# Inverse-softmax-sum broadcast: the DMA that spreads each head's inverses from DRAM into SBUF moves from the sync queue to the scalar queue

A Trainium2 kernel in raw Bass, reviewed for correctness before it was run.

## The reference

~~~python
import numpy as np
import jax
import jax.numpy as jnp
def _softmax(x, axis=-1):
    return jax.nn.softmax(x, axis=axis)
def _gelu(x):
    return jax.nn.gelu(x, approximate=True)
def _silu(x):
    return jax.nn.silu(x)
def _sigmoid(x):
    return jax.nn.sigmoid(x)
def _layernorm(x, axis=-1, eps=1e-05):
    m = jnp.mean(x, axis=axis, keepdims=True)
    v = jnp.var(x, axis=axis, keepdims=True)
    return (x - m) / jnp.sqrt(v + eps)
def _scatter_add(tgt, idx, src, axis=0):
    return tgt.at[idx].add(src)
def _segment_sum(src, seg, n):
    return jax.ops.segment_sum(src, seg, n)
kernel_name = 'mk_seq_postln_d1_jaxref_r4_b59cee'
def setup_inputs(seed: int=0):
    np.random.seed(seed)
    _w = jnp.asarray
    def _L0_attn_setup():
        import jax, jax.numpy as jnp
        import numpy as np
        IN_FEATURES = 512
        HEAD_NUM = 64
        D = IN_FEATURES // HEAD_NUM
        SCALE = float(np.sqrt(D))
        key = jax.random.key(seed)
        ks = jax.random.split(key, 9)
        F = IN_FEATURES
        x = jax.random.normal(ks[0], (4, 256, F), dtype=jnp.float32)
        w = lambda k: jax.random.normal(k, (F, F), dtype=jnp.float32) * 0.02
        b = lambda k: jax.random.normal(k, (F,), dtype=jnp.float32) * 0.01
        return {'x': x, 'Wq': w(ks[1]), 'bq': b(ks[2]), 'Wk': w(ks[3]), 'bk': b(ks[4]), 'Wv': w(ks[5]), 'bv': b(ks[6]), 'Wo': w(ks[7]), 'bo': b(ks[8])}
    _L0_attn_in = _L0_attn_setup()
    def _L0_ffn_setup():
        import jax, jax.numpy as jnp
        import numpy as np
        TOPK = 6
        CAP = 256
        ROUTE_SCALE = 1.0
        key = jax.random.key(seed)
        k = jax.random.split(key, 6)
        B, T, C = (2, 512, 512)
        E, H, HS = (64, 64, 128)
        std = 0.01
        return {'x': jax.random.normal(k[0], (B, T, C), jnp.float32), 'w_gate': jax.random.normal(k[1], (C, E), jnp.float32) * std, 'w_shared_up': jax.random.normal(k[2], (C, 2 * HS), jnp.float32) * std, 'w_shared_down': jax.random.normal(k[3], (HS, C), jnp.float32) * std, 'w_up': jax.random.normal(k[4], (E, C, 2 * H), jnp.float32) * std, 'w_down': jax.random.normal(k[5], (E, H, C), jnp.float32) * std}
    _L0_ffn_in = _L0_ffn_setup()
    _d = {'L0_attn_x': _L0_attn_in['x'], 'L0_attn_Wq': _L0_attn_in['Wq'], 'L0_attn_bq': _L0_attn_in['bq'], 'L0_attn_Wk': _L0_attn_in['Wk'], 'L0_attn_bk': _L0_attn_in['bk'], 'L0_attn_Wv': _L0_attn_in['Wv'], 'L0_attn_bv': _L0_attn_in['bv'], 'L0_attn_Wo': _L0_attn_in['Wo'], 'L0_attn_bo': _L0_attn_in['bo'], 'L0_ffn_w_gate': _L0_ffn_in['w_gate'], 'L0_ffn_w_shared_up': _L0_ffn_in['w_shared_up'], 'L0_ffn_w_shared_down': _L0_ffn_in['w_shared_down'], 'L0_ffn_w_up': _L0_ffn_in['w_up'], 'L0_ffn_w_down': _L0_ffn_in['w_down']}
    _x0 = _d['L0_attn_x']
    _d['L0_attn_x'] = jax.random.normal(jax.random.fold_in(jax.random.key(seed), 1), (1, 2048, 512), dtype=_x0.dtype)
    del _x0
    return _d
def reference(L0_attn_x, L0_attn_Wq, L0_attn_bq, L0_attn_Wk, L0_attn_bk, L0_attn_Wv, L0_attn_bv, L0_attn_Wo, L0_attn_bo, L0_ffn_w_gate, L0_ffn_w_shared_up, L0_ffn_w_shared_down, L0_ffn_w_up, L0_ffn_w_down):
    def _L0_attn_ref(x, Wq, bq, Wk, bk, Wv, bv, Wo, bo):
        import jax, jax.numpy as jnp
        import numpy as np
        IN_FEATURES = 512
        HEAD_NUM = 64
        D = IN_FEATURES // HEAD_NUM
        SCALE = float(np.sqrt(D))
        B, S, F = x.shape
        d = D
        h = F // d
        q = x @ Wq + bq
        k = x @ Wk + bk
        v = x @ Wv + bv
        def to_heads(t):
            return t.reshape(B, S, d, h).transpose(0, 2, 1, 3)
        q, k, v = (to_heads(q), to_heads(k), to_heads(v))
        scores = jnp.einsum('bdsh,bdth->bdst', q, k) / SCALE
        weights = jax.nn.softmax(scores, axis=-1)
        feats = jnp.einsum('bdst,bdth->bdsh', weights, v)
        feats = feats.transpose(0, 2, 1, 3).reshape(B, S, F)
        return feats @ Wo + bo
    def _L0_ffn_ref(x, w_gate, w_shared_up, w_shared_down, w_up, w_down):
        import jax, jax.numpy as jnp
        import numpy as np
        TOPK = 6
        CAP = 256
        ROUTE_SCALE = 1.0
        B, T, C = x.shape
        E = w_gate.shape[1]
        x_flat = x.reshape(-1, C)
        N = x_flat.shape[0]
        su = x_flat @ w_shared_up
        y_s, g_s = jnp.split(su, 2, axis=-1)
        shared = jax.nn.silu(g_s) * y_s @ w_shared_down
        scores = jax.nn.sigmoid(x_flat @ w_gate)
        _, topk_idx = jax.lax.top_k(scores, TOPK)
        w = jnp.take_along_axis(scores, topk_idx, axis=-1)
        w = w / w.sum(-1, keepdims=True) * ROUTE_SCALE
        flat_e = topk_idx.reshape(-1)
        oh = jax.nn.one_hot(flat_e, E, dtype=jnp.int32)
        pos = jnp.take_along_axis(jnp.cumsum(oh, axis=0), flat_e[:, None], axis=1)[:, 0] - 1
        valid = pos < CAP
        pos_c = jnp.where(valid, pos, CAP - 1)
        token_ids = jnp.repeat(jnp.arange(N), TOPK)
        x_disp = jnp.zeros((E, CAP, C), x.dtype).at[flat_e, pos].set(x_flat[token_ids], mode='drop')
        up = jnp.einsum('ecd,edh->ech', x_disp, w_up)
        g_r, v_r = jnp.split(up, 2, axis=-1)
        h_r = jax.nn.silu(g_r) * v_r
        out_r = jnp.einsum('ech,ehd->ecd', h_r, w_down)
        y_ts = out_r[flat_e, pos_c]
        y_ts = jnp.where(valid[:, None], y_ts, 0.0)
        routed = (y_ts.reshape(N, TOPK, C) * w[:, :, None]).sum(axis=1)
        return (shared + routed).reshape(B, T, C)
    x = L0_attn_x
    x = _layernorm(x + _L0_attn_ref(x, L0_attn_Wq, L0_attn_bq, L0_attn_Wk, L0_attn_bk, L0_attn_Wv, L0_attn_bv, L0_attn_Wo, L0_attn_bo), axis=-1)
    x = _layernorm(x + _L0_ffn_ref(x, L0_ffn_w_gate, L0_ffn_w_shared_up, L0_ffn_w_shared_down, L0_ffn_w_up, L0_ffn_w_down), axis=-1)
    return x
_drawn_inputs = setup_inputs
def setup_inputs(seed=0):
    import zlib
    import numpy as np
    out = dict(_drawn_inputs(seed))
    spreads = {}
    factors = {'L0_attn_Wq': 8.0,
     'L0_attn_bq': 8.0,
     'L0_attn_Wk': 8.0,
     'L0_attn_bk': 8.0,
     'L0_attn_Wv': 7.693,
     'L0_attn_bv': 8.0,
     'L0_attn_Wo': 6.288,
     'L0_attn_bo': 5.907,
     'L0_ffn_w_gate': 8.0,
     'L0_ffn_w_shared_up': 8.0,
     'L0_ffn_w_shared_down': 8.0,
     'L0_ffn_w_up': 8.0,
     'L0_ffn_w_down': 8.0}
    for name, (base, spread) in spreads.items():
        noise = np.random.default_rng([zlib.crc32(name.encode()), seed]).standard_normal(out[name].shape)
        drawn = base * np.exp(spread * noise) if base else spread * noise
        out[name] = jnp.asarray(drawn.astype(out[name].dtype))
    for name, factor in factors.items():
        out[name] = (out[name] * factor).astype(out[name].dtype)
    return out
~~~

## The kernel before

This version passed the check below.

Parts that the change does not touch are left out, as marked.

~~~python
from contextlib import ExitStack
import numpy as np
import concourse.bass as bass
from concourse import mybir
F32 = mybir.dt.float32
F32R = mybir.dt.float32r
BF16 = mybir.dt.bfloat16
U32 = mybir.dt.uint32
ALU = mybir.AluOpType
ACT = mybir.ActivationFunctionType
AX = mybir.AxisListType
P = 128
BANK = 512
def ticks():
    now = [0]
    def to(n):
        while now[0] < n:
            now[0] += 1
            yield
    return to
def side_step(jobs):
    for job in jobs[:]:
        if next(job, "over") == "over":
            jobs.remove(job)
def build(nc, x, x_t, Wq, bq, Wk, bk, Wv, bv, Wo, bo, w_gate, w_sup, w_sdown, w_up, w_down, out):
    _, T, C = x.shape
    D = 64
    H = C // D
    SCALE = float(np.sqrt(8.0))
    E = w_gate.shape[2]
    HE = w_down.shape[1]
    HS = w_sdown.shape[0]
    KC = C // P
    TOPK, CAP, EPS = 6, 256, 1e-5
    NT = T // P
    QC = 256
    QT = QC // P
    NCH = T // QC
    HALF = T // 2
    KT4 = T // P // 4
    SKIP = 1 << 17
    WITH = C + TOPK
    CODE_E, CODE_0 = 1 << 14, 1 << 21
    ZW = WITH // 7
    ctx = ExitStack()
    with ctx:
        def sb(name, shape, dt=F32, stack=ctx):
            return stack.enter_context(nc.sbuf_tensor(name, shape, dt))
        def sem(name):
            return ctx.enter_context(nc.semaphore(name))
        def hbm(name, shape, dt=F32):
            return nc.dram_tensor(name, shape, dt).ap()
# ... lines 53 to 56 left out
        zero_hbm = hbm("zero_hbm", (P, 2 * WITH))
        inv_hbm = hbm("inv_hbm", (2, P, QT))
        slots = [ctx.enter_context(nc.psum_tensor(f"slot{i}", [P, 2 * BANK], F32)) for i in range(3)]
        pv_acc = ctx.enter_context(nc.psum_tensor("pv_acc", [P, BANK], F32))
        misc = ctx.enter_context(nc.psum_tensor("misc", [P, BANK], F32))
# ... lines 62 to 138 left out
        feats.append(sb("feats1", [P, H // 2, QC], F32, att))
        inv_all = [sb(f"inv_all{i}", [P, QC], F32, att) for i in range(2)]
        resid += [sb(f"resid{i}", [P, WITH], F32, att) for i in range(QT, 2 * QT)]
        att.close()
        NB, NY, NU, DEFER = 8, 4, 4, 3
# ... lines 144 to 170 left out
        NP, ND = 13 + DEFER, 6
# ... lines 172 to 179 left out
        LATE_ROWS = (0, 1, 3)
        NG, BY_PE = 7, 3
# ... lines 182 to 210 left out
        d_moved, d_feats, d_st, d_st_late = (sem(f"dma_{n}") for n in ("moved", "feats", "x1_store", "x1_store_late"))
        d_inv, d_spread, g_scaled = sem("dma_inverse_store"), sem("dma_inverse_spread"), sem("pool_scaled")
        d_scat = [sem(f"dma_scatter{j}") for j in range(2)]
        d_resid = [sem(f"dma_resid{j}") for j in range(QT)]
        SH = NT // 2 - DEFER
        NI = SH + E
# ... lines 217 to 226 left out
        STEPS, LAG = 4, 6
        LAST = NCH * H * STEPS
        NS = NT // 2
        V_LATE = 2
# ... lines 231 to 236 left out
        LEAD = 3
# ... lines 238 to 242 left out
        takes += [("q", n) for n in range(8)] + [("v", g) for g in range(NS - V_LATE)]
        for s in range(LAST + LAG):
            takes += ([("turn", s - LAG)] if s >= LAG else []) + ([("scores", s)] if s < LAST else [])
            takes += [("v", NS - V_LATE + s)] if s < V_LATE else []
        for n in range(-LEAD, NI + 1):
# ... lines 248 to 256 left out
        def wait_bank(e, take, bank):
# ... lines 258 to 260 left out
            if kind == "k":
                e.wait_ge(v_klo, 2 * n + 2)
            elif kind == "q":
                e.wait_ge(v_qlo, n + 1)
            elif kind == "v":
                e.wait_ge(v_vadd, n + 1)
            elif kind == "scores":
                e.wait_ge(v_min, n + 1)
            elif kind == "turn" and bank == 0:
                e.wait_ge(v_lo, lo_count(n, 0))
            elif kind == "turn" and n % 2:
                e.wait_ge(a_copy, n // 2 + 1)
            elif kind == "turn":
                e.wait_ge(v_lo, lo_count(n, 1))
            elif kind == "flip":
                e.wait_ge(v_rlo, n + 1)
            elif kind == "up":
                e.wait_ge(v_hid, n + 1)
            elif n < SH or n >= NI:
                e.wait_ge(v_base, n + 1 if n < SH else n - E + 1)
            else:
# ... lines 282 to 293 left out
        def hid_free(e, n):
            if n >= NI:
                e.wait_ge(p_down, max(NI, n - 1))
            elif n >= SH:
                pair = (n - SH) // 2
                e.wait_ge(p_down, SH - 1 + SH % 2 if pair == 0 else SH + 2 * (pair - 1))
            elif n >= 2:
                e.wait_ge(p_down, n - 1)
        def y_free(e, n):
# ... lines 303 to 317 left out
        NZ, Z_EARLY = T * TOPK // (2 * P), 39
        bv_all = wo_sb[:, 0, :]
        AHEAD, K_ROUTE, END = NB - 1, 16, NCH - 1
# ... lines 321 to 333 left out
        def attention_over(e):
            e.wait_ge(p_scores, LAST)
            e.wait_ge(p_pv, LAST)
        def head_out(e, m):
            if m % 2:
                e.wait_ge(d_feats, 16 * (m // 2 + 1))
            else:
                e.wait_ge(g_scaled, m + 1)
        def feats_of(c):
            return feats[c % 2]
# ... lines 344 to 368 left out
        def rows_free(e, b, g):
            if g >= NB:
                e.wait_ge(p_flip, SH + g - NB + 1)
                e.wait_ge(v_rowat, 2 * ((g - NB) // 2) + 1)
            elif b < SH - 1 or b == NS - 1:
                e.wait_ge(p_flip, min(b + 1, SH))
                e.wait_ge(v_base, min(b + 1, SH))
            else:
                attention_over(e)
        def load_rows(e, n):
            b = rows_of_item(n)
            if n >= NI:
# ... lines 381 to 383 left out
                e.dma_start(rows[b][:, :, 0:C], x1_rows[group_of(n)]).then_inc(d_r[b], 16)
            elif n >= SH:
                rows_free(e, b, n - SH)
                if n < SH + NB:
                    for j in range(2):
                        e.wait_ge(d_scat[j], 16 * TOPK * NCH)
                e.dma_start(rows[b][:, :, :], disp_rows[n - SH]).then_inc(d_r[b], 16)
            else:
# ... lines 392 to 396 left out
        def load_up(e, pair):
            b = pair % NP
            if pair >= NP:
                for g in (2 * (pair - NP), 2 * (pair - NP) + 1):
                    e.wait_ge(a_uphi, g + 1)
                    low_made(e, g)
            elif pair >= NB // 2:
                attention_over(e)
                if pair == 10:
                    head_out(e, NCH * H - 1)
                if 11 <= pair < 13:
                    e.wait_ge(p_proj, 2 * NCH)
                    for j in range(2):
                        e.wait_ge(d_scat[j], 16 * TOPK * END)
                    e.wait_ge(d_st, 16 * (NT - 4))
                    e.wait_ge(d_st_late, 32)
                if pair == 12:
                    for j in range(2):
                        e.wait_ge(v_route[j], K_ROUTE * NCH)
            elif pair == NB // 2 - 1:
                e.wait_ge(v_route[1], K_ROUTE * END + 9)
            else:
                head_used(e, H - 1)
            e.dma_start(up_pairs[b][:, :, :, :], w_up[pair]).then_inc(d_up[b], 16)
        def load_down(e, pair):
            b = pair % ND
            if pair < ND:
                attention_over(e)
                if pair >= NB // 2:
                    head_out(e, NCH * H - 1)
            else:
                e.wait_ge(p_down, y_pair(SH + 2 * (pair - ND)))
            e.dma_start(down_w[b][:, :], w_down[2 * pair:2 * pair + 2].rearrange("g h n -> (g h) n")).then_inc(d_down[b], 16)
        LAST_TILE, BESIDE, PIECES = NT - 1, NT - 4, 3
        FINAL = [range(t, t + 2) for t in range(0, BESIDE, 2)] + [range(t, t + 1) for t in range(BESIDE, NT)]
# ... lines 432 to 447 left out
        def sync(e):
# ... lines 449 to 462 left out
            load_w(KC)
            e.dma_start(bv_all, bv.partition_broadcast(P)).then_inc(d_bv, 16)
            load_w(KC + 1)
            e.dma_start(wg_sb[:, :, :], w_gate[:, :, :]).then_inc(d_once, 16)
            e.dma_start(bo_all[:, :], bo.partition_broadcast(P)).then_inc(d_once, 16)
            e.wait_ge(g_const, 5)
            def zero_disp(pieces):
                for g in pieces:
                    e.dma_start(disp_pieces[g], zero_hbm).then_inc(d_zero, 16)
            e.dma_start(zero_hbm.rearrange("p (u n) -> p u n", n=ZW), zeros[:, :].unsqueeze(1).to_broadcast(
                [P, 2 * WITH // ZW, ZW])).then_inc(d_fill, 16)
            e.wait_ge(d_fill, 16)
            zero_disp(range(0, 16))
            for n in range(8):
                pair, g = divmod(n, 2)
                e.wait_ge(v_qlo, n + 1)
                for part, src in ((0, q_hi[g]), (1, q_lo[g])):
                    e.dma_start(q_hbm[pair, part, :, g * 2 * BANK:(g + 1) * 2 * BANK],
                                src[:, :].bitcast(F32)).then_inc(d_qst[g], 16)
                if n < 7:
                    zero_disp(range(16 + n, 17 + n))
            def load_q(m):
                c, h = divmod(m, H)
                if m >= 2:
                    e.wait_ge(p_scores, 4 * (m - 2) + 4)
                src = q_hbm[h // 2, :, (h % 2) * D:(h % 2 + 1) * D, c * QC:(c + 1) * QC].rearrange("s c q -> c s q")
                for half in (slice(0, D), slice(D, P)):
                    e.dma_start(q_stack[m % 2][half, :, :].bitcast(F32), src).then_inc(d_q[m % 2], 16)
            for g in range(2):
                e.wait_ge(d_qst[g], 32 * (H // 2))
            e.wait_ge(p_q, 8)
            load_q(0)
            load_q(1)
            zero_disp(range(23, Z_EARLY))
            def store_x1(t, j):
                e.wait_ge(v_norm, t + 1)
                e.dma_start(x1_hbm[t * P:(t + 1) * P, :], resid[t % (2 * QT)][:, 0:C]).then_inc(
                    d_st if t < NT - 4 else d_st_late, 16)
            def chunk_end(c):
                to = ticks()
                yield from to(P0)
                store_x1(2 * c, 0)
                yield from to(P1)
                store_x1(2 * c + 1, 1)
                yield from to(P1 + 30)
            def load_resid(c, j):
                if c == END:
                    head_used(e, keys_under_rows(NS - 1))
                elif c >= 2:
                    e.wait_ge(d_scat[j], 16 * TOPK * (c - 1))
                    e.wait_ge(d_st, 16 * 2 * (c - 1))
                e.dma_start(rows_of_chunk(c, j), x_tiles[c * QT + j]).then_inc(d_resid[j], 16)
            def load_for_shared(s):
                if s in (10, 14, 18):
                    for n in range((s - 10) // 2, min((s - 10) // 2 + 2, SH - 1)):
                        load_rows(e, n)
                elif s == 23:
                    for j in range(QT):
                        load_resid(END, j)
                elif s == 24:
                    head_used(e, 4)
                    e.dma_start(sup_w[:, :, :], w_sup[:, :, :]).then_inc(d_sup, 16)
                    e.dma_start(sdown_w[:, :], w_sdown).then_inc(d_sup, 16)
                elif s in (33, 35, 37):
                    load_up(e, (s - 33) // 2)
            def store_inverse(m):
                e.wait_ge(v_inv, m + 1)
                if m >= 2:
                    e.wait_ge(d_spread, 16 * (m - 1))
                e.dma_start(inv_hbm[m % 2], row_inv[:, :]).then_inc(d_inv, 16)
            def spread_inverse(m):
                e.wait_ge(d_inv, 16 * (m + 1))
                if m >= 2:
                    e.wait_ge(g_scaled, m - 1)
                e.dma_start(inv_all[m % 2][0:D, :],
                            inv_hbm[m % 2].rearrange("p j -> (p j)").partition_broadcast(D)).then_inc(d_spread, 16)
            jobs = []
            for s in range(LAST + LAG + 4):
                mj, uj = divmod(s - LAG - 2, STEPS)
                if mj >= 0 and uj == STEPS - 1:
                    e.wait_ge(a_acc, mj + 1)
                    if mj >= 2:
                        head_out(e, mj - 2)
                    e.dma_start(moved[mj % 2][0:D, :], acc[D:P, :]).then_inc(d_moved, 16)
                mf, uf = divmod(s - LAG - 4, STEPS)
                if mf >= 0 and uf == STEPS - 1 and mf % 2:
                    e.wait_ge(g_scaled, mf + 1)
                    e.dma_start(feats_of(mf // H)[D:P, (mf % H) // 2, :], moved[1][0:D, :]).then_inc(d_feats, 16)
                m, u = divmod(s - LAG, STEPS)
                if 0 <= m < NCH * H and u == 1:
                    store_inverse(m)
                elif 0 <= m < NCH * H and u == 3:
                    spread_inverse(m)
                if s < LAST and s % STEPS == STEPS - 1 and s // STEPS + 2 < NCH * H:
                    load_q(s // STEPS + 2)
                side_step(jobs)
                mv, uv = divmod(s - LAG - 1, STEPS)
                if mv >= 0 and uv == STEPS - 1 and mv % H == H - 1 and mv // H < END:
                    jobs.append(chunk_end(mv // H))
                if s >= 30 and (s - 30) % 32 == 0 and (s - 30) // 32 < END:
                    load_resid((s - 30) // 32, 0)
                if s >= 40 and (s - 40) % 32 == 0 and (s - 40) // 32 < END:
                    load_resid((s - 40) // 32, 1)
                load_for_shared(s - END * H * STEPS)
                if s == STEPS:
                    e.wait_ge(v_vadd, NS)
                    e.dma_start(wo_sb[:, :, :], Wo[:, :, :]).then_inc(d_wo, 16)
                elif s >= 2 * STEPS and s % STEPS == 1:
                    first = Z_EARLY + 2 * (s // STEPS - 2)
                    zero_disp(range(first, min(first + 2, E)))
                if s % STEPS == 1 and E <= s < E + STEPS * NZ:
                    e.dma_start(y_pieces[(s - E) // STEPS], zero_hbm[:, 0:2 * C]).then_inc(d_yzero, 16)
                side_step(jobs)
            for pair in range(NB // 2):
                load_down(e, pair)
            for pair in range(NB // 2, NP):
                if pair != 12:
                    load_up(e, pair)
            for pair in range(NB // 2, ND):
                load_down(e, pair)
            load_up(e, NB // 2 - 1)
            for n in range(SH, SH + NU):
                load_rows(e, n)
            load_up(e, 12)
            loaded, ups = SH + NU, NP
            for n in range(SH - 2, NI):
                while loaded < NI and loaded <= n + (AHEAD if loaded < SH + NB else NB + 1):
                    load_rows(e, loaded)
                    loaded += 1
                for pair in range(ups, min(E // 2, (n + 2 * NP - SH + 4) // 2)):
                    load_up(e, pair)
                    ups = pair + 1
                pair = (n - SH) // 2 + ND - 2
                if (n - SH) % 2 == 0 and ND <= pair < E // 2:
                    load_down(e, pair)
            for d in range(DEFER):
                load_rows(e, NI + d)
            e.wait_ge(d_yzero, 16 * NZ)
            for b in range(NY):
                e.wait_ge(d_y[b], 32 * (E // NY))
            for u in range(NT):
                if u >= NG:
                    e.wait_ge(v_acc, acc_before(u - NG + 1))
                if u < LAST_TILE:
                    e.dma_start(got[u % NG][:, :, :], y_tiles[u]).then_inc(d_got[u % NG], 16)
                else:
                    for i in range(PIECES):
                        two = slice(2 * i, 2 * i + 2)
                        e.dma_start(got[u % NG][:, two, :], y_tiles[u][:, two, :]).then_inc(d_last[i], 16)
            e.wait_ge(d_o, 16 * NT)
            e.wait_ge(d_wo, 16)
            e.wait_ge(d_sup, 32)
        def gpsimd(e):
            e.memset(ident[:, :], 0.0).then_inc(g_const, 1)
            e.wait_ge(g_const, 1)
            e.affine_select(out=ident[:, :], in_=ident[:, :], compare_op=ALU.not_equal, fill=1.0, base=0,
                            pattern=[[-1, P]], channel_multiplier=1).then_inc(g_const, 1)
            e.memset(zeros[:, :], 0.0).then_inc(g_const, 1)
            e.memset(half_neg[:, :], -0.5)
            e.memset(count_so_far[:, :], 0.0)
            e.iota(iota_e[:, :], [[1, E]], base=0, channel_multiplier=0, allow_small_or_imprecise_dtypes=True)
            e.iota(code_row[:, :, :], [[P * TOPK, NT], [1, TOPK]], base=CODE_0, channel_multiplier=TOPK,
                   allow_small_or_imprecise_dtypes=True)
# ... lines 626 to 693 left out
            jobs = []
            for s in range(LAST + LAG + 4):
                r = s - LAG
                if 0 <= r < LAST and r % 2:
                    m, u = divmod(r, STEPS)
                    e.wait_ge(a_copy, r // 2 + 1)
# ... lines 700 to 712 left out
                if mj >= 0 and uj == STEPS - 1:
# ... lines 714 to 720 left out
                    e.wait_ge(g_join, mj + 1)
                    e.wait_ge(d_spread, 16 * (mj + 1))
                    e.tensor_tensor(
                        (joined if mj % 2 else feats_of(c)[0:D, k, :]).rearrange("d (j p) -> d j p", j=QT),
                        joined.rearrange("d (j p) -> d j p", j=QT),
                        inv_all[mj % 2][0:D, :].rearrange("d (p j) -> d j p", j=QT), ALU.mult).then_inc(g_scaled, 1)
                side_step(jobs)
            while jobs:
# ... lines 729 to 743 left out
                        e.wait_ge(d_yzero, 16 * NZ)
                    g, y = i - SH, i % NY
                    e.wait_ge(v_rowat, 2 * (g // 2) + 2)
                    y_made(e, g)
                    for t in range(2):
                        e.indirect_dma_start(
                            y_hbm, bass.IndirectOffsetOnAxis(row_at[:, 2 * g + t:2 * g + t + 1], 0),
                            y_out[y][:, t, :], None, bounds_check=T * TOPK - 1,
                            oob_is_err=False).then_inc(d_y[y], 16)
                side_step(jobs)
            for n, part in enumerate(FINAL):
                tiles = slice(part.start, part.stop)
                if LAST_TILE in part:
                    e.wait_ge(v_fin, measured(n) - 1)
                    e.tensor_tensor(f_rstd[:, tiles], f_mv[:, tiles, 1], half_neg[:, :], ALU.pow).then_inc(g_froot, 1)
                    continue
                e.wait_ge(v_fin, measured(n))
                e.tensor_tensor(f_rstd[:, tiles], f_mv[:, tiles, 1], half_neg[:, :].to_broadcast([P, len(part)]),
                                ALU.pow).then_inc(g_froot, 1)
                e.wait_ge(g_froot, 2 * n + 1)
                e.tensor_tensor(f_shift[:, tiles], f_shift[:, tiles], f_rstd[:, tiles], ALU.mult).then_inc(g_froot, 1)
        def scalar(e):
            def split_weights(i):
                m, ks = w_piece(i)
                e.wait_ge(d_w[i], 16)
                if m == 2:
                    e.wait_ge(p_k, 8)
                e.activation(w_hi[m % 2][:, ks, :], w_raw[m][:, ks, :], ACT.Copy).then_inc(a_whi, 1)
            def split_x(i):
                g, ks = x_piece(i)
                e.wait_ge(d_x[i], 16)
                e.activation(x_hi[:, 4 * g:4 * g + 4, ks, :].rearrange("p t k q -> p k t q"),
                             x_raw[g][:, ks, :].rearrange("p k (t q) -> p k t q", t=4), ACT.Copy).then_inc(a_xhi, 1)
            for i in range(KC):
                split_weights(i)
                split_x(i)
            split_x(KC)
            e.wait_ge(d_bias, 32)
            for n in range(8):
                g, pair = divmod(n, H // 2)
                e.wait_ge(p_k, n + 1)
                if n == 3:
                    e.wait_ge(v_xlo, KC + 3)
                for odd in range(2):
                    hi = slice(odd * D, (odd + 1) * D)
                    e.activation(k_stack[hi, 2 * pair + odd, g * 2 * BANK:(g + 1) * 2 * BANK],
                                 slot_of_take("k", n)[hi, :], ACT.Identity,
                                 bias=bias_k[hi, pair:pair + 1]).then_inc(a_khi, 1)
                if n < 2:
                    split_x(KC + 1 + n)
                if n == 4:
                    split_weights(KC)
            split_weights(KC + 1)
            for n in range(8):
                pair, g = divmod(n, 2)
                e.wait_ge(p_q, n + 1)
                if n >= 2:
                    e.wait_ge(d_qst[g], 32 * pair)
                e.activation(q_hi[g][:, :], slot_of_take("q", n)[:, :], ACT.Identity,
                             bias=bias_q[:, pair:pair + 1]).then_inc(a_qhi, 1)
            for g in range(NS):
                e.wait_ge(v_vadd, g + 1)
                if g == 2:
                    for i in range(2):
                        e.wait_ge(d_qst[i], 32 * (H // 2))
                for t in range(2):
                    e.activation(v_pair[:, 2 * g + t, :, 0:D],
                                 v_plain[g % 2][:, t, :].rearrange("p (h c) -> p h c", h=H),
                                 ACT.Copy).then_inc(a_vhi, 1)
            constants_in(e)
            def flip_x1(c, j):
                e.wait_ge(p_x1t, 2 * c + j + 1)
                if j and c < END:
                    e.wait_ge(v_route[0], K_ROUTE * c + 9)
                elif c and not j:
                    e.wait_ge(v_route[1], K_ROUTE * (c - 1) + 9)
                e.activation(routing_of(c, j).x1_t[:, :, :], bank_of(c, j)[:, :].rearrange("p (k q) -> p k q", k=KC),
                             ACT.Copy).then_inc(a_x1t, 1)
            def raise_score(c, j):
                e.wait_ge(p_gate, 2 * c + j + 1)
                e.activation(routing_of(c, j).score[:, :], bank_of(c, j)[:, 0:E], ACT.Exp,
                             scale=-1.0).then_inc(a_score, 1)
            def chunk_end(c):
                to = ticks()
                yield from to(P0 + 2)
                flip_x1(c, 0)
                yield from to(P0 + 4)
                raise_score(c, 0)
                yield from to(P1 + 2)
                flip_x1(c, 1)
                yield from to(P1 + 4)
                raise_score(c, 1)
                yield from to(P1 + 30)
            def last_end(c):
                to = ticks()
                yield from to(after(-1, 2))
                flip_x1(c, 0)
                raise_score(c, 0)
                yield from to(after(0, 1))
                flip_x1(c, 1)
                yield from to(after(0, 2))
                raise_score(c, 1)
            jobs = []
            for s in range(LAST + LAG + 4):
                r = s - LAG
                m, u = divmod(r, STEPS)
                mj, uj = divmod(r - 2, STEPS)
                if mj >= 0 and uj == STEPS - 1:
                    e.wait_ge(p_pv, STEPS * (mj + 1))
                    if mj:
                        e.wait_ge(g_join, mj)
                    e.activation(acc[:, :], pv_acc[:, 0:QC], ACT.Copy).then_inc(a_acc, 1)
                if 0 <= r < LAST:
                    view = slot_of_take("turn", r)[:, :].rearrange("p (t q) -> p t q", t=4)
                    b = u % 2
                    if r >= 2:
                        e.wait_ge(p_pv, r - 1)
                    for half in range(2):
                        two = slice(2 * half, 2 * half + 2)
                        e.wait_ge(p_turned, 2 * r + half + 1)
                        e.activation(p_hi[b][:, two, :], view[:, two, :], ACT.Copy).then_inc(a_phi, 1)
                    if u % 2:
                        e.activation(prob[:, m % 2, :, (4 * u + 2) * P:(4 * u + 4) * P], view[:, 2:4, :],
                                     ACT.Copy).then_inc(a_copy, 1)
                side_step(jobs)
                mv, uv = divmod(s - LAG - 1, STEPS)
                if mv >= 0 and uv == STEPS - 1 and mv % H == H - 1 and mv // H < END:
                    jobs.append(chunk_end(mv // H))
                if s == LAST + 4:
                    e.wait_ge(d_sup, 32)
                    head_used(e, H - 1)
                    e.activation(sup_hi[:, :, :], sup_w[:, :, :], ACT.Copy).then_inc(a_suphi, 1)
                if 3 <= s < LAST + 3:
                    me, ue = divmod(s - 3, STEPS)
                    half, j = divmod(ue, QT)
                    e.wait_ge(v_min, 4 * me + 2 + j + 1)
                    keys = prob[:, me % 2, j, half * HALF:(half + 1) * HALF]
                    e.activation(keys, keys, ACT.Exp, bias=row_min[:, me % 2, j, 1:2], scale=-1.0,
                                 accum_out=row_sum[:, me % 2, j, half:half + 1]).then_inc(a_exp, 1)
                side_step(jobs)
            attention_over(e)
            jobs = [last_end(END)]
            for n in range(-LEAD, NI + 1):
                for f in flips_at(n):
                    e.wait_ge(p_flip, f + 1)
                    if f >= LEAD:
                        e.wait_ge(p_up, f - LEAD + 1)
                    e.activation(rows_hi[f % LEAD][:, :, :],
                                 slot_of_take("flip", f)[:, :].rearrange("p (k q) -> p k q", k=KC),
                                 ACT.Copy).then_inc(a_rhi, 1)
                for g in split_at(n):
                    e.wait_ge(d_up[g // 2 % NP], 16 * (g // 2 // NP + 1))
                    if g >= NU:
                        e.wait_ge(p_up, SH + g - NU + 1)
                    e.activation(up_hi[g % NU][:, :, :], up_w(g), ACT.Copy).then_inc(a_uphi, 1)
                side_step(jobs)
                i = n + 1
                if 0 <= i < NI:
                    o = i % 2
                    width, gate = up_parts(i)[:2]
                    e.wait_ge(p_up, i + 1)
                    if i >= 2:
                        e.wait_ge(v_hid, i - 1)
                    if i < SH:
                        e.activation(gate_e[o][0:width, :], gate, ACT.Tanh, scale=0.5).then_inc(a_gate, 1)
                    else:
                        e.activation(gate_e[o][0:width, :], gate, ACT.Silu).then_inc(a_gate, 1)
                side_step(jobs)
                for i in outputs_at(n):
                    e.wait_ge(p_down, y_pair(i))
                    y_free(e, i)
                    e.activation(y_out[i % NY][:, :, :],
                                 slot_of_take("down", i)[:, :].rearrange("p (t n) -> p t n", t=2),
                                 ACT.Copy).then_inc(a_y, 1)
                side_step(jobs)
            for d in range(DEFER):
                e.wait_ge(p_flip, NI + d + 1)
                e.wait_ge(p_up, NI)
                e.activation(rows_hi[LATE_ROWS[d]][:, :, :],
                             slot_of_take("flip", NI + d)[:, :].rearrange("p (k q) -> p k q", k=KC),
                             ACT.Copy).then_inc(a_rhi, 1)
            for i in range(NI, NI + DEFER):
                width, gate = up_parts(i)[:2]
                e.wait_ge(p_up, i + 1)
                e.wait_ge(v_hid, i - 1)
                e.activation(gate_e[i % 2][0:width, :], gate, ACT.Silu).then_inc(a_gate, 1)
            def make_diag(u):
                if u >= 2:
                    e.wait_ge(p_comb, u - 1)
                for i, k in enumerate(by_pe(u)):
                    e.activation(diag(u, i), ident[:, :], ACT.Copy, scale=weight_of[:, u, k:k + 1]).then_inc(a_diag, 1)
            def normalize_out(u):
                e.wait_ge(g_froot, 2 * part_of[u] + 2)
                e.activation(base[:, u, :], base[:, u, :], ACT.Identity, bias=f_shift[:, u:u + 1],
                             scale=f_rstd[:, u:u + 1]).then_inc(a_out, 1)
            def store_out(u):
                if u == LAST_TILE:
                    e.wait_ge(v_last, 1)
                else:
                    e.wait_ge(a_out, u + 1)
                e.dma_start(out_tiles[u], base[:, u, :]).then_inc(d_o, 16)
            for u in range(NT + 4):
                if u < NT:
                    make_diag(u)
                if u >= 4:
                    store_out(u - 4)
                if 3 <= u < NT + 2:
                    normalize_out(u - 3)
        def diag(u, k):
            return rows[DEFER + u % 2][:, 0, k * P:(k + 1) * P]
# ... lines 954 to 962 left out
        def vector(e):
# ... lines 964 to 1151 left out
            jobs = []
            for s in range(LAST + LAG + 4):
                side_step(jobs)
                r = s - LAG
                m, u = divmod(r, STEPS)
                if 0 <= r < LAST:
                    b = u % 2
                    view = slot_of_take("turn", r)[:, :].rearrange("p (t q) -> p t q", t=4)
# ... lines 1160 to 1165 left out
                if mv >= 0 and uv == STEPS - 1 and mv % H == H - 1 and mv // H < END:
                    jobs.append(chunk_end(mv // H))
                if s == LAST + 5:
                    e.wait_ge(a_suphi, 1)
                    e.tensor_tensor(sup_lo[:, :, :], sup_w[:, :, :], sup_hi[:, :, :].bitcast(F32),
                                    ALU.subtract).then_inc(v_suplo, 1)
                if s < LAST:
                    ms, us = divmod(s, STEPS)
                    half, j = divmod(us, QT)
# ... lines 1175 to 1185 left out
                if s < V_LATE:
                    low_v(NS - V_LATE - 1 + s)
                    add_v(NS - V_LATE + s)
                elif s == V_LATE + 1:
                    low_v(NS - 1)
                if 0 <= r < LAST and u == 1:
                    e.wait_ge(a_exp, 4 * m + 4)
                    if m:
                        e.wait_ge(d_inv, 16 * m)
                    e.tensor_tensor(row_inv[:, :], row_sum[:, m % 2, :, 0], row_sum[:, m % 2, :, 1],
                                    ALU.add).then_inc(v_sum, 1)
# ... lines 1197 to 1299 left out
        def tensor(e):
# ... lines 1301 to 1308 left out
            def project(name, n, g, pair, w, halves=(0, 1)):
                slot = slot_of_take(name, n)
                wait_bank(e, (name, n), 0)
                def operands(k):
                    if (name, n, half) == ("k", 0, 0):
                        e.wait_ge(v_wlo, k + 1)
                        e.wait_ge(v_xlo, k + 1)
                    elif k == 0:
                        e.wait_ge(v_xlo, KC + 2 * g + half)
                cols = slice(pair * P, (pair + 1) * P)
# ... lines 1319 to 1341 left out
            constants_in(e)
            misc_read, late_read = [], [(a_acc, NCH * H)]
            def reads_of(c, j):
                return late_read if c == END and j else misc_read
# ... lines 1346 to 1410 left out
            jobs = []
            for s in range(LAST + LAG + 4):
                r = s - LAG
                m, u = divmod(r, STEPS)
                if 0 <= r < LAST:
                    view = slot_of_take("turn", r)[:, :].rearrange("p (t q) -> p t q", t=4)
                    wait_bank(e, ("turn", r), 0)
                    wait_bank(e, ("turn", r), 1)
                    e.wait_ge(a_exp, 4 * m + 2 * (u // 2) + 2)
                    for t in range(4):
# ... lines 1421 to 1423 left out
                        if t % 2:
                            made.then_inc(p_turned, 1)
                if s < LAST:
                    ms, us = divmod(s, STEPS)
                    half, j = divmod(us, QT)
# ... lines 1429 to 1441 left out
                mv, uv = divmod(rv, STEPS)
                if rv >= 0 and rv < LAST:
                    b = uv % 2
                    if rv == 0:
# ... lines 1446 to 1524 left out
            for n in range(-LEAD, NI + 1):
# ... lines 1526 to 1530 left out
                if 0 <= n + 1 < SH:
                    shared_up(n + 1, (n + 1) % LEAD)
                elif SH <= n + 1 < NI:
                    expert_up(n + 1)
                side_step(jobs)
# ... lines 1536 to 1565 left out
_INS = ["L0_attn_x", "L0_attn_Wq", "L0_attn_bq", "L0_attn_Wk", "L0_attn_bk", "L0_attn_Wv", "L0_attn_bv",
        "L0_attn_Wo", "L0_attn_bo", "L0_ffn_w_gate", "L0_ffn_w_shared_up", "L0_ffn_w_shared_down",
        "L0_ffn_w_up", "L0_ffn_w_down"]
_BLOCKED = ["L0_attn_Wq", "L0_attn_Wk", "L0_attn_Wv", "L0_attn_Wo", "L0_ffn_w_gate", "L0_ffn_w_shared_up",
            "L0_ffn_w_up"]
_OUTS = [((1, 2048, 512), "float32")]
def kernel(**inputs):
# ... lines 1573 to 1578 left out
    def pass_in(name, a):
        a = np.ascontiguousarray(a)
        arrays[name] = a
        args.append(nc.dram_tensor(name, a.shape, mybir.dt.from_np(a.dtype), kind="ExternalInput").ap())
    for name in _INS:
        a = np.asarray(inputs[name])
        if name in ("L0_attn_bq", "L0_attn_bk"):
            a = a.reshape(-1, P).T
        elif name in _BLOCKED:
            a = by_partition(a)
            if name == "L0_ffn_w_up":
# ... lines 1590 to 1593 left out
    for i, (shape, dtype) in enumerate(_OUTS):
        dt = mybir.dt.from_np(np.dtype(dtype))
        args.append(nc.dram_tensor(f"out_{i}", shape, dt, kind="ExternalOutput").ap())
# ... lines 1597 to 1600 left out
~~~

## The change

Each head's inverse row sums go to a small DRAM buffer and return broadcast over 64 partitions, so that gpsimd can scale the head's output. Until now sync issued both halves and stood waiting for its own store before the broadcast. The change leaves the store on sync and issues the broadcast from scalar's attention loop at the same step (`u == 3`). Sync's in-order stream no longer stalls on that DRAM round trip and can go on issuing its other DMAs.

~~~diff
--- before.py
+++ after.py
@@ -529,14 +529,8 @@
                 e.wait_ge(v_inv, m + 1)
                 if m >= 2:
                     e.wait_ge(d_spread, 16 * (m - 1))
                 e.dma_start(inv_hbm[m % 2], row_inv[:, :]).then_inc(d_inv, 16)
-            def spread_inverse(m):
-                e.wait_ge(d_inv, 16 * (m + 1))
-                if m >= 2:
-                    e.wait_ge(g_scaled, m - 1)
-                e.dma_start(inv_all[m % 2][0:D, :],
-                            inv_hbm[m % 2].rearrange("p j -> (p j)").partition_broadcast(D)).then_inc(d_spread, 16)
             jobs = []
             for s in range(LAST + LAG + 4):
                 mj, uj = divmod(s - LAG - 2, STEPS)
                 if mj >= 0 and uj == STEPS - 1:
@@ -550,10 +544,8 @@
                     e.dma_start(feats_of(mf // H)[D:P, (mf % H) // 2, :], moved[1][0:D, :]).then_inc(d_feats, 16)
                 m, u = divmod(s - LAG, STEPS)
                 if 0 <= m < NCH * H and u == 1:
                     store_inverse(m)
-                elif 0 <= m < NCH * H and u == 3:
-                    spread_inverse(m)
                 if s < LAST and s % STEPS == STEPS - 1 and s // STEPS + 2 < NCH * H:
                     load_q(s // STEPS + 2)
                 side_step(jobs)
                 mv, uv = divmod(s - LAG - 1, STEPS)
@@ -810,8 +802,14 @@
                     e.activation(v_pair[:, 2 * g + t, :, 0:D],
                                  v_plain[g % 2][:, t, :].rearrange("p (h c) -> p h c", h=H),
                                  ACT.Copy).then_inc(a_vhi, 1)
             constants_in(e)
+            def spread_inverse(m):
+                e.wait_ge(d_inv, 16 * (m + 1))
+                if m >= 2:
+                    e.wait_ge(g_scaled, m - 1)
+                e.dma_start(inv_all[m % 2][0:D, :],
+                            inv_hbm[m % 2].rearrange("p j -> (p j)").partition_broadcast(D)).then_inc(d_spread, 16)
             def flip_x1(c, j):
                 e.wait_ge(p_x1t, 2 * c + j + 1)
                 if j and c < END:
                     e.wait_ge(v_route[0], K_ROUTE * c + 9)
@@ -879,8 +877,10 @@
                     e.wait_ge(v_min, 4 * me + 2 + j + 1)
                     keys = prob[:, me % 2, j, half * HALF:(half + 1) * HALF]
                     e.activation(keys, keys, ACT.Exp, bias=row_min[:, me % 2, j, 1:2], scale=-1.0,
                                  accum_out=row_sum[:, me % 2, j, half:half + 1]).then_inc(a_exp, 1)
+                if 0 <= r < LAST and u == 3:
+                    spread_inverse(m)
                 side_step(jobs)
             attention_over(e)
             jobs = [last_end(END)]
             for n in range(-LEAD, NI + 1):
~~~

## The check

The check is the build for the chip, then a run in the instruction-level simulator with its race detector on. The run must end, and the outputs must be finite and agree with the reference within bounds. The ways it can end:

A. it passes
B. a data race: two accesses to the same memory (SBUF, PSUM or DRAM) that nothing orders, a PSUM bank conflict among them
C. a semaphore race: a wait that different increments can meet, or an increment or clear that is not ordered with a wait and can change what the wait sees
D. deadlock or hang: instructions wait on each other for ever, whether the build finds the cycle, the simulator stops, or the run times out
E. NaN or inf turns up in an output or on the way
F. wrong values: finite, but they differ from the reference by more than the check allows
G. a read of memory that was never written or still holds another tile's data, or an access out of bounds
H. the build refuses the kernel: no space, an operand or instruction that the hardware rules do not allow, or a check of the builder such as low-precision accumulation
I. the chip stops the program with an error

## The review, before the run

**Counts.** `LAST` = 8·8·4 = 256 and `LAG` = 6. The new call runs when `0 <= r < LAST and u == 3`, at s = 4m+9 for m = 0..63. That is 64 spreads, the last at s = 261, inside the loop, which ends at 265. `m, u` come from `divmod(r, STEPS)` at the top of the trip and nothing visible rebinds them. Increments of `d_inv` and `d_spread` still total 16·64 each, and each semaphore has a single issuing queue.

**Deadlock.** This is the main new risk, because scalar now blocks on sync.
- At s = 4m+9 scalar needs `d_inv` ≥ 16(m+1), which is sync's `store_inverse(m)` at s = 4m+7.
- In that step sync first waits `a_acc` ≥ m. Scalar makes it at its own s = 4m+7, two steps earlier.
- `head_out` then needs at most `g_scaled` ≥ m-2 or the matching `d_feats`. Both rest on spread m-3 or older.
- The store needs `v_inv` ≥ m+1. Vector's sum at s = 4m+7 needs `a_exp` ≥ 4m+4, and scalar's fourth exp of head m is at s = 4m+6. Scalar at s = 4m+8 already waits for vector's `v_min` of step 4m+7, so this adds little.
- The store also needs `d_spread` ≥ 16(m-1), which is spread m-2, issued at s = 4m+1.
- Scalar's wait `g_scaled` ≥ m-1 concerns head m-2. Scalar already waited for that head's join (`g_join` ≥ m-1) at s = 4m+7, and the scale follows the join directly.
- Sync's late key-buffer waits: `head_used(H-1)` at s = 257 needs scores that end at s = 255. `head_used(4)` at s = 248 needs scores that end near s = 243. Scalar's `d_sup` wait at s = 260 needs sync only past s = 248.
- At the tail, sync at s = 265 waits `g_scaled` 64. Spread 63 left scalar at s = 261, after store 63 at s = 259.

Every edge listed points to the same or an earlier step, and no cycle appears.

**`inv_hbm`, two buffers.** Store m writes and spread m reads after scalar's `e.wait_ge(d_inv, 16 * (m + 1))`. Store m+2 overwrites after sync's wait `d_spread` ≥ 16(m+1). That also orders it after store m, since spread m was issued behind `d_inv`.

**`d_inv` sharing.** Sync no longer waits on it. Store m+1 still needs `v_inv` m+2, and vector waited `d_inv` ≥ 16(m+1) before rewriting `row_inv`. Two stores are never in flight together, and `row_inv` stays protected.

**`inv_all`.** Spread m overwrites slot m%2 after `g_scaled` ≥ m-1, so gpsimd has finished head m-2. Gpsimd reads behind `d_spread` ≥ 16(mj+1).

**Reuse after `att.close()`.** Sync's last wait in its attention loop is `g_scaled` ≥ 64. Through gpsimd and `d_spread` this covers every spread and every store, so leaving `d_inv` off sync loses no ordering for later loads.

**Least trust: `d_spread`.** Spread m+1 may be issued while spread m is unfinished, because `g_scaled` ≥ m only proves spread m-1. The Trainium skill's page "DMA: Bandwidth & Descriptors" warns that completion is not FIFO per issuing engine and that two DMAs sharing a semaphore can satisfy a wait early. In the old code too nothing visible made sync wait for the previous head's scale at odd spreads: the `mf % 2` branch did so only before even ones. That version passed. The change extends the pattern to even spreads, with four steps between issues. It is weak on hardware but no new kind of event for the detector.

**Legality and numerics.** Scalar already issues DMAs (`store_out`). This one is a plain fp32 copy with a broadcast DRAM source, with no cast and no PSUM. Names resolve in the enclosing `build` scope. Arithmetic is untouched.

A 91, B 2, C 3, D 3, E 0, F 0, G 0, H 1, I 0.
Forecast: A

## The result

The version failed with a semaphore race.

~~~text
SemaphoreRace: Activation (I-3274) increments semaphore 195:dma_inverse_spread from 16 to 32 and is not ordered after Pool (I-1447)'s wait for it >= 16, which can be met by Activation (I-3240) (incremented it to 16) and also by this update: on hardware the wait may pass after either.
~~~

## The repair

A later version passed the same check. Against the failing version:

~~~diff
--- before.py
+++ after.py
@@ -799,20 +799,20 @@
                     for i in range(2):
                         e.wait_ge(d_qst[i], 32 * (H // 2))
                 for t in range(2):
                     e.activation(v_pair[:, 2 * g + t, :, 0:D],
                                  v_plain[g % 2][:, t, :].rearrange("p (h c) -> p h c", h=H),
                                  ACT.Copy).then_inc(a_vhi, 1)
             constants_in(e)
             def spread_inverse(m):
                 e.wait_ge(d_inv, 16 * (m + 1))
-                if m >= 2:
-                    e.wait_ge(g_scaled, m - 1)
+                if m:
+                    e.wait_ge(g_scaled, m)
                 e.dma_start(inv_all[m % 2][0:D, :],
                             inv_hbm[m % 2].rearrange("p j -> (p j)").partition_broadcast(D)).then_inc(d_spread, 16)
             def flip_x1(c, j):
                 e.wait_ge(p_x1t, 2 * c + j + 1)
                 if j and c < END:
                     e.wait_ge(v_route[0], K_ROUTE * c + 9)
                 elif c and not j:
                     e.wait_ge(v_route[1], K_ROUTE * (c - 1) + 9)
                 e.activation(routing_of(c, j).x1_t[:, :, :], bank_of(c, j)[:, :].rearrange("p (k q) -> p k q", k=KC),
~~~

## Why

**The fault.** `d_spread` counts spreads, 16 each. Spread m raises it from 16·m to 16·(m+1). Pool waits in head mj with `e.wait_ge(d_spread, 16 * (mj + 1))` and scales with `inv_all[mj % 2]`. That wait means "spread mj has landed" only if spread mj+1 cannot add to the count before spread mj has landed in full. Ordering spread mj+1 after the end of Pool's wait ensures this.

The guard in the failing version does not give that:

`if m >= 2:` / `e.wait_ge(g_scaled, m - 1)`

This protects the two buffers of `inv_all`, so that slot m%2 is free after head m-2. It lets spread m start while Pool has not yet passed its wait for spread m-1. The semaphore has one outstanding value too many.

**The message, counted out.**
- The update to 16 (I-3240) is spread 0.
- The update from 16 to 32 (I-3274) is spread 1.
- A Pool wait for >= 16 is the one with mj = 0.

For m = 1 the guard is skipped altogether. Spread 1 waits only for `d_inv` >= 32, which says that store 1 has landed and nothing about Pool.

Scalar's other visible waits do not help. Spread 1 is issued at s = 13. The first `g_join` wait on scalar is `if mj: e.wait_ge(g_join, mj)` with mj = 1, at s = 15. Even `g_join` would not suffice: Pool's visible lines wait for `g_join` first and for `d_spread` after it.

So nothing shown orders spread 1's increments behind Pool's wait, and either spread can supply them. That is what the tool states.

**What the move took away.** On sync, the branch `mf % 2` waits `g_scaled` >= mf + 1. With mf = m-1 it runs at s = 4m+9, ahead of spread m in the same trip, for every even m from 2 on. That ordered even spreads behind the previous head's scale. Scalar has no such wait, so even spreads lost that order.

**The repair.** `if m:` / `e.wait_ge(g_scaled, m)` replaces the guard.
- `g_scaled` reaches m when the scale of head m-1 completes on Pool. Pool reaches that instruction only after its wait for `d_spread` >= 16·m.
- Spread m is therefore issued after that wait has passed, for every m from 1 to 63.
- The new wait also implies the old one, so the reuse of `inv_all` stays safe.

This is a cure, not a silencing. At most one spread is now outstanding against Pool's wait, and the count has one meaning there. By the printed code both changed lines matter: the condition brings in m = 1, and the threshold covers all later heads. The repair leaves the broadcast on scalar, and `store_inverse`, `d_inv` and `inv_hbm` as they are, so these three are not at fault.

**Not settled.** The message names m = 1, an odd spread. In the version before, sync's visible waits ahead of spread 1 contain no `g_scaled` either, yet that version passed. Perhaps something other than a `g_scaled` wait ordered the pair. No run shown decides that. The lost `mf % 2` cover alone does not explain this first message.

## On a chip

It could do harm, though no run shows it. The Trainium skill's page "DMA: Bandwidth & Descriptors" says that a DMA's engines post their increments separately, and that two DMAs in flight on one semaphore can satisfy a wait before the first has landed. By the code, Pool could then scale a head with parts of `inv_all` that still lack its inverses, giving wrong values without an error. How likely that is with four steps between spreads was not measured.

## The review in hindsight

The review found the exact pair and then let it go. It named `d_spread` as least trusted and wrote that "Spread m+1 may be issued while spread m is unfinished, because `g_scaled` ≥ m only proves spread m-1". That is the fault.

The step that went wrong is "That version passed", followed by "no new kind of event for the detector". It assumed that the same visible pattern on another queue must get the same verdict. But the issuing engine had changed, and with it every wait outside `spread_inverse` that precedes the spread in program order. For `d_spread` the review names no wait on scalar that replaces sync's.

The review also wrote "The change extends the pattern to even spreads". It thus saw that an ordering had been lost, and still gave C a chance of 3.

The printed code shows the gap without a run. Pool waits for 16·(mj+1). Nothing printed keeps spread mj+1 behind that wait; `g_scaled` >= mj+1 on the issuer would. For spread m the guard gives m-1 where that takes m, and nothing at all for m = 1. The paragraph on deadlock and the counts hold up.

## What to carry to other kernels

When a DMA moves to another issuing engine, list the waits that stood before it in the old engine's stream and find each one in the new stream. Check a counting semaphore apart from its buffers: with two buffers the data may allow two transfers outstanding, but a wait for count n can be met early if the next transfer may add to the count before the earlier one has fully landed, so look for what orders the next transfer after that landing or after the wait. Start with the first trips, where guards such as `if m >= 2` are off. That an earlier version passed with a similar visible pattern does not close the gap.
